# A change to a kernel

A Trainium2 kernel in raw Bass. Each change is traced through the code before it is run; then its result is given, and at the end why.

## The inputs

From the reference program:

~~~python
kernel_name = 'mk_flamingo_gated_d1_seqx_r2_5c27f4'
~~~

The reference program's inputs, by name, type and shape:

~~~text
x: float32 [32, 512, 512]
ctx_1024: float32 [32, 512, 512]
g_xattn: float32 [1]
g_ffn: float32 [1]
L0_xattn_igate_w: float32 [8, 1536]
L0_xattn_igate_b: float32 [8]
L0_xattn_fgate_w: float32 [8, 1536]
L0_xattn_fgate_b: float32 [8]
L0_xattn_out_w: float32 [512]
L0_ffn_Wr: float32 [512, 8]
L0_ffn_br: float32 [8]
L0_ffn_W_up: float32 [4, 512, 1365]
L0_ffn_b_up: float32 [4, 1365]
L0_ffn_W_down: float32 [8, 1365, 512]
L0_ffn_b_down: float32 [8, 512]
~~~

## The kernel

This version passes the check below. Parts that the changes do not touch are left out, as marked.

~~~python
import numpy as np
import concourse.bass as bass
from concourse import mybir
from concourse.alu_op_type import AluOpType as ALU
from contextlib import ExitStack
FP32 = mybir.dt.float32
FP32R = mybir.dt.float32r
BF16 = mybir.dt.bfloat16
FP16 = mybir.dt.float16
U16 = mybir.dt.uint16
I32 = mybir.dt.int32
U32 = mybir.dt.uint32
ACT = mybir.ActivationFunctionType
AX = mybir.AxisListType
P = 128
E_DIM = 512
TILES = 4
SEQ = TILES * P
HEADS = 8
DH = E_DIM // HEADS
PAIRS = HEADS // 2
CH = E_DIM // P
VW = DH + 1
NEXP = 8
FDIM = int(E_DIM * 4 * (2.0 / 3.0))
FCH = -(-FDIM // P)
FLAST = FDIM - (FCH - 1) * P
SPARE = P - FLAST
LAID = 2 * FLAST - SPARE
XW = E_DIM + NEXP
QD = 32
# ... lines 32 to 34 left out
XBUF = 5
VBUF = 2
CRING = 3
class Line:
    def __init__(self, sem):
        self.sem, self.n = sem, 0
    def inc(self, instruction, by=1):
        instruction.then_inc(self.sem, by)
        self.n += by
        return self.n
class Chain:
    def __init__(self, eng, sem):
        self.eng, self.line = eng, Line(sem)
    def __call__(self, instruction):
        self.eng.wait_ge(self.line.sem, self.line.inc(instruction))
def spread(ap, axis, n):
    ap = ap.unsqueeze(axis)
    return ap.to_broadcast([n if i == axis else s for i, s in enumerate(ap.shape)])
def newton_rsqrt(step, eng, y, v, t):
# ... lines 54 to 60 stand in the diff
    xf_v = dram["xf"].rearrange("(b j p) w -> b p j w", j=TILES, p=P)
    ident, identb, ones = consts["ident"], consts["identb"], consts["ones"]
    with ExitStack() as ctx:
        def sb(name, shape, dt=FP32):
            return ctx.enter_context(nc.sbuf_tensor(name, shape, dt))
        def pb(name, shape, dt=FP32):
            return ctx.enter_context(nc.psum_tensor(name, shape, dt))
        def sem(name):
            return ctx.enter_context(nc.semaphore(name))
        xs = sb("xs", [P, XBUF, TILES, E_DIM])
# ... lines 71 to 73 left out
        xfT = sb("xfT", [P, CH, SEQ])
        qT = sb("qT", [P, 2, CH, SEQ])
        kT = sb("kT", [P, 2, CH, SEQ])
        xfb = sb("xfb", [P, TILES, E_DIM])
        C = sb("C", [P, CRING * 2, SEQ])
        qw = sb("qw", [P, 2, SEQ - P])
        uv = sb("uv", [P, TILES - 1, HEADS, VW])
        S = sb("S", [P, TILES - 1, PAIRS, VW])
# ... lines 82 to 85 left out
        low = sb("low", [P, P]); cs = sb("cs", [P, P]); rise = sb("rise", [P, P]); fall = sb("fall", [P, P])
        wt = sb("wt", [P, P]); nr = sb("nr", [P, P])
        ends = sb("ends", [P, 2, TILES]); prior = sb("prior", [P, 2, TILES]); steps = sb("steps", [P, 2, HEADS])
# ... lines 89 to 93 left out
        Wr = sb("Wr", [P, CH, QD]); br = sb("br", [P, 1]); Wo = sb("Wo", [P, E_DIM])
# ... lines 95 to 99 left out
        lt = sb("lt", [P, TILES, NEXP]); mx = sb("mx", [P, TILES]); sx = sb("sx", [P, TILES]); ex = sb("ex", [P, TILES, NEXP])
        gwr = C[0:16, 0:3, :].rearrange("g n e -> g (n e)")
        draft = C[:, 4:6, :].rearrange("k a (h s) -> k (a h) s", s=P)
        T = [pb("T0", [P, SEQ]), pb("T1", [P, SEQ])]
        EX = pb("EX", [P, 2, SEQ])
        QK = pb("QK", [P, 2, SEQ])
        A = pb("A", [P, 2, TILES, P])
        names = ("tfull ta td clear ldw q lnv lnl gg rr xf2 gi gs ls cs xt xp nm nz xm into zx gx "
                 "ee dd qk cc af an sq sr x2 x2v lex smx hs vc uv "
# ... lines 109 to 117 stand in the diff
            b1, b2, b4, b5 = i - 1, i - 2, i - 4, i - 5
            plan = [("qw", b2, 0, "dve", 1), ("q", b1, 0, "act", 0), ("st", b2, 0, "dve", 1), ("k", b1, 0, "act", 0), ("st", b2, 1, "dve", 1),
                    ("q", b1, 1, "act", 0), ("st", b2, 2, "dve", 1), ("k", b1, 1, "act", 0),
                    ("qw", b2, 1, "dve", 1), ("q", b1, 2, "act", 0), ("k", b1, 2, "act", 1), ("q", b1, 3, "act", 0), ("lg", b5, 0, "act", 1),
                    ("k", b1, 3, "act", 0),
                    ("qw", b2, 2, "dve", 0), ("lt", b5, 0, "dve", 0), ("shift", b1, 0, "dve", 0), ("qw", b2, 3, "dve", 0),
                    ("xfT", b4, 0, "act", 0), ("gates", b1, 0, "dve", 1),
                    ("xfT", b4, 1, "act", 0), ("xfT", b4, 2, "act", 0), ("turn", b1, 0, "dve", 1), ("xfT", b4, 3, "act", 0)]
            return [f for f in plan if live(f[1])]
        number, bank, freed, ahead, counts, latest = {}, {}, {}, {}, {"act": 0, "dve": 0}, {}
        for i in range(NB + 5):
# ... lines 129 to 142 left out
        def wait_filled(eng, kind, b, k):
            eng.wait_ge(s["tfull"], number[kind, b, k] + 1)
# ... lines 145 to 150 left out
        def weigh_heads(step, eng, b, tiles):
            scale = rr[:, 0:N1].rearrange("p (j h) -> p j h", h=HEADS)
            for j in range(tiles.start, tiles.stop):
                n = nsb[:, b % 2, j, :, 0:DH]
                ins = eng.tensor_tensor(n, n, spread(scale[:, j, :], 2, DH), ALU.mult)
            step(ins)
        def weigh_columns(step, eng, b, tiles):
            for j in range(tiles.start, tiles.stop):
                n = nsb[:, b % 2, j, :, 0:DH]
                ins = eng.tensor_tensor(n, n, Wo[:, :].rearrange("p (h d) -> p h d", d=DH), ALU.mult)
            step(ins)
            for j in range(tiles.start, tiles.stop):
                xb = xs[:, b % XBUF, j, :].rearrange("p (h d) -> p h d", d=DH)
                ins = eng.tensor_tensor(xb, xb, nsb[:, b % 2, j, :, 0:DH], ALU.add)
            return ins
        with nc.Block() as block:
            @block.sync
            def _(sp):
                def store_x2(b):
                    if 0 <= b < NB:
                        wait_x2(sp, b)
                        sp.dma_start(out_v[b], xs[:, b % XBUF, :, :]).then_inc(s_xst[b % XBUF], 16)
                def store_rows(b):
                    if 0 <= b < NB:
                        sp.wait_ge(s["xf2"], b + 1)
                        sp.dma_start(xf_v[b][:, :, 0:E_DIM], xfb[:, :, :]).then_inc(s_rows, 16)
                def store_probabilities(b):
                    if 0 <= b < NB:
                        sp.wait_ge(s["smx"], b + 1)
                        sp.dma_start(xf_v[b][:, :, E_DIM:XW], sm_all[:, b * TILES:(b + 1) * TILES, :]).then_inc(s_probs, 16)
                sp.dma_start(xs[:, 0, :, :], x_v[0]).then_inc(s_xl[0], 16)
                sp.dma_start(kraw[:, 0, :, :], c_v[0]).then_inc(s_cd[0], 16)
                sp.wait_ge(s["clear"], 1)
                sp.dma_start(gwr[0:8, :], io["igw"]).then_inc(s["ldw"], 16)
                sp.dma_start(gwr[8:16, :], io["fgw"]).then_inc(s["ldw"], 16)
                for row in range(0, P, HEADS):
                    bias = io["fgb"] if row % QD < 2 * HEADS else io["igb"]
                    sp.dma_start(gbias[row:row + HEADS, :], bias.unsqueeze(1)).then_inc(s["ldw"], 16)
                for j in range(TILES):
                    sp.dma_start(br[QD * j:QD * j + NEXP, :], io["br"].unsqueeze(1)).then_inc(s["ldw"], 16)
                sp.dma_start(Wr[:, :, 0:NEXP], io["Wr"].rearrange("(c p) n -> p c n", p=P)).then_inc(s["ldw"], 16)
                sp.dma_start(Wo[:, :], io["outw"].partition_broadcast(P)).then_inc(s["ldw"], 16)
                for b in range(1, min(XBUF, NB)):
                    if b < VBUF:
                        sp.dma_start(kraw[:, b % VBUF, :, :], c_v[b]).then_inc(s_cd[b % VBUF], 16)
                    sp.dma_start(xs[:, b % XBUF, :, :], x_v[b]).then_inc(s_xl[b % XBUF], 16)
                for i in range(NB + 5):
                    if XBUF <= i < NB:
                        sp.wait_ge(s_xst[i % XBUF], 16 * (i // XBUF))
                        sp.wait_ge(s["xf2"], i - XBUF + 1)
                        sp.dma_start(xs[:, i % XBUF, :, :], x_v[i]).then_inc(s_xl[i % XBUF], 16)
                    if VBUF <= i < NB:
                        wait_filled(sp, "st", i - VBUF, TILES - 2)
                        sp.wait_ge(s["vc"], i - VBUF + 1)
                        sp.dma_start(kraw[:, i % VBUF, :, :], c_v[i]).then_inc(s_cd[i % VBUF], 16)
# ... lines 206 to 215 stand in the diff
                for n in range(2):
                    step(pool.memset(vc[:, n, :, :, DH:VW], 1.0))
                def constants():
                    step(pool.memset(draft[:, :, :], 0.0))
                    step(pool.memset(later[:, :], 0.0))
                    for row in range(0, P, HEADS):
                        if row % QD < 2 * HEADS:
                            step(pool.affine_select(out=draft[:, :, :], in_=draft[:, :, :], compare_op=ALU.not_equal, fill=1.0,
                                                    base=-row, pattern=[[-1, HEADS], [0, P]], channel_multiplier=1))
                        if row % QD == 0 and row:
                            step(pool.affine_select(out=later[:, :], in_=later[:, :], compare_op=ALU.not_equal, fill=1.0,
                                                    base=row, pattern=[[-1, P]], channel_multiplier=1))
                    step(pool.tensor_copy(selP[:, :, :], draft[:, :, 0:DH]))
                    step(pool.tensor_scalar(sel[:, :, :], draft[:, :, :], -1.0, None, ALU.mult))
                    step(pool.memset(lows[:, :], 1.0))
                    step(pool.affine_select(out=lows[:, :], in_=lows[:, :], compare_op=ALU.is_ge, fill=0.0,
                                            base=-HEADS, pattern=[[-QD, TILES]], channel_multiplier=1))
                    step(pool.affine_select(out=lows[:, :], in_=lows[:, :], compare_op=ALU.is_ge, fill=0.0,
                                            base=2 * HEADS - 1, pattern=[[QD, TILES]], channel_multiplier=-1))
# ... lines 235 to 237 left out
                    step(pool.affine_select(out=shift[:, :], in_=shift[:, :], compare_op=ALU.not_equal, fill=1.0,
                                            base=-2 * HEADS, pattern=[[-1, P]], channel_multiplier=1))
                    step(pool.memset(own[:, :], 1.0))
                    step(pool.affine_select(out=own[:, :], in_=own[:, :], compare_op=ALU.is_ge, fill=0.0,
                                            base=0, pattern=[[-QD, TILES]], channel_multiplier=1))
                    step(pool.affine_select(out=own[:, :], in_=own[:, :], compare_op=ALU.is_ge, fill=0.0,
                                            base=QD - 1, pattern=[[QD, TILES]], channel_multiplier=-1))
                    step(pool.memset(unseen[:, :], 0.0))
                    step(pool.affine_select(out=unseen[:, :], in_=unseen[:, :], compare_op=ALU.is_ge, fill=-BIG,
                                            base=-QD, pattern=[[-QD, TILES]], channel_multiplier=1))
                    step(pool.memset(spot[:, :, :], 0.0))
                    step(pool.affine_select(out=spot[:, :, :], in_=spot[:, :, :], compare_op=ALU.not_equal, fill=1.0,
                                            base=-QD, pattern=[[-QD, 2], [-1, HEADS]], channel_multiplier=1))
                    step(pool.memset(maskneg[:, :], 0.0))
                    m = maskneg[:, :].rearrange("p (j s) -> p j s", j=TILES)
                    step(pool.affine_select(out=m, in_=m, compare_op=ALU.is_ge, fill=-BIG, base=0,
                                            pattern=[[0, TILES], [1, P]], channel_multiplier=-1))
                    pool.wait_ge(s["ldw"], 24 * 16)
                    pool.wait_ge(tg["sem"], tg["ready"])
                    pool.tensor_scalar(Wo[:, :], Wo[:, :], tg["ap"][:, 0:1], None, ALU.mult).then_inc(s["prep1"], 1)
                    pool.wait_ge(s["prep1"], 1)
                def centred_values(b):
# ... lines 260 to 265 left out
                    for j in range(TILES):
                        ins = pool.tensor_tensor(vc[:, b % 2, j, :, 0:DH], src[:, j, :, :], spread(hs[:, j * HEADS:(j + 1) * HEADS], 2, DH), ALU.subtract)
                    ins.then_inc(s["vc"], 1)
                    pool.wait_ge(s["vc"], b + 1)
                def weigh_v(b):
# ... lines 271 to 273 left out
                    for j in range(TILES - 1):
                        ins = pool.tensor_tensor(uv[:, j, :, :], vc[:, b % 2, j, :, :], spread(tm[:, b % 2, 0, j, :], 2, VW), ALU.mult)
# ... lines 276 to 303 left out
                def turned(kind, b, c):
                    t = filled(act, kind, b, c)
                    act.activation((qT if kind == "q" else kT)[:, b % 2, c, :], t[:, :], ACT.Copy).then_inc(s["ta"], 1)
# ... lines 307 to 451 left out
                pe.wait_ge(consts["sem"], consts["ready"])
# ... lines 453 to 456 left out
                def turn(kind, b, c):
                    src, blocks = (q, None) if kind == "q" else (kraw, b % VBUF)
                    t = fill(pe, kind, b, c)
                    for j in range(TILES):
                        rows = q[:, j, :] if kind == "q" else kraw[:, b % VBUF, j, :]
                        mm = pe.transpose(t[:, j * P:(j + 1) * P], rows[:, c * P:(c + 1) * P], ident[:, :])
                    mm.then_inc(s["tfull"], 1)
# ... lines 464 to 836 left out
class Weights:
    def __init__(self, nc, io, ctx):
        def sb(name, shape, dt):
            return ctx.enter_context(nc.sbuf_tensor(name, shape, dt))
        self.io = io
        self.up = [sb("up_hi", [P, CH, FDIM], FP32R), sb("up_lo", [P, CH, FDIM], FP32R)]
# ... lines 843 to 848 left out
        self.laid = ctx.enter_context(nc.semaphore("w_laid"))
        self.pieces = weight_pieces()
    def parts(self, m):
        kind, e, a, b = self.pieces[m]
# ... lines 853 to 861 left out
        for c in range(a, b):
            rows = P if c < FCH - 1 else FLAST
# ... lines 864 to 873 left out
    def hi(self, act, m):
        act.wait_ge(*self.due(m))
        for _, raw, hi, _ in self.parts(m):
            ins = act.activation(hi, raw, ACT.Copy)
        ins.then_inc(self.hi_done, 1)
    def lo(self, eng, m):
        eng.wait_ge(self.hi_done, m + 1)
        for _, raw, hi, lo in self.parts(m):
            ins = eng.tensor_tensor(lo, raw, hi.bitcast(FP32), ALU.subtract)
        ins.then_inc(self.lo_done, 1)
    def lay(self, eng, e):
        eng.wait_ge(self.lo_done, self.upto("down", e))
        hi, lo, second = (w.bitcast(FP32) for w in (self.down[0][:, FCH - 1, :], self.down[1][:, FCH - 1, :], self.second[:, :]))
        eng.dma_start(hi[FLAST:P, :], lo[0:SPARE, :]).then_inc(self.laid, 16)
        eng.dma_start(second[0:FLAST, :], hi[0:FLAST, :]).then_inc(self.laid, 16)
        eng.dma_start(second[FLAST:LAID, :], lo[SPARE:FLAST, :]).then_inc(self.laid, 16)
    def upto(self, kind, e):
        return max(m for m, p in enumerate(self.pieces) if p[0] == kind and p[1] <= e) + 1
class Select:
    TOP_BIT = 29
    LOWER = 16
    HUGE = float(1 << 40)
    def __init__(self, nc, ctx, sm_all, slots, ident, K):
        def sb(name, shape, dt=FP32):
# ... lines 898 to 941 stand in the diff
            .then_inc(self.made, 1)
    def product(self, pe, e, i):
        kind, g = self.steps[i]
        bank, pc = self.bank, self.bank[:, 511:512]
        if e or i:
            pe.wait_ge(self.asked, len(self.steps) * e + i)
# ... lines 948 to 954 stand in the diff
        elif kind == "base":
# ... lines 956 to 970 stand in the diff
        self.step(dve.tensor_scalar(self.begun[:, 0:n], row, self.base[:, :], None, ALU.is_ge))
        return dve.scalar_tensor_tensor(out=self.within[g % 2][:, 0:n], in0=row, scalar=self.past[:, :], in1=self.begun[:, 0:n],
                                        op0=ALU.is_lt, op1=ALU.mult)
    def decide(self, dve, e, i):
        kind, g = self.steps[i]
        bank, pc = self.bank, self.bank[:, 511:512]
        if self.step is None:
            self.step = Chain(dve, self.own)
        step = self.step
        halves = self.V[:, :].bitcast(U16)
# ... lines 981 to 1006 stand in the diff
                dve.tensor_scalar(self.same[:, :], self.V[:, :], least, 0.0, ALU.is_equal, ALU.add, accum_out=self.ties[:, :])\
                    .then_inc(self.asked, 1)
                dve.wait_ge(self.asked, len(self.steps) * e + i + 1)
                step(dve.tensor_tensor_scan(self.rank[:, :], self.same[:, :], self.same[:, :], 0.0, ALU.add, ALU.bypass))
        elif kind == "ties":
            step(dve.tensor_scalar(self.need[:, :], pc, -1.0, float(self.K), ALU.mult, ALU.add))
            step(dve.scalar_tensor_tensor(out=self.same[:, :], in0=self.rank[:, :], scalar=self.need[:, :], in1=self.same[:, :], op0=ALU.is_le, op1=ALU.mult))
            step(dve.tensor_tensor(self.over[:, :], self.over[:, :], self.same[:, :], ALU.add))
            step(dve.tensor_tensor_scan(self.rank[:, :], self.over[:, :], self.over[:, :], 0.0, ALU.add, ALU.bypass))
            dve.tensor_copy(self.taken[:, :], self.rank[:, P - 1:P]).then_inc(self.asked, 1)
        elif kind == "base":
            step(dve.tensor_copy(self.base[:, :], pc))
# ... lines 1019 to 1032 stand in the diff
            a, b = self.groups[g][0], self.groups[g][-1] + 1
            dve.tensor_copy(self.slots[:, e * self.KC + a:e * self.KC + b], self.token[:, a:b]).then_inc(self.ids, 1)
# ... lines 1035 to 1043 stand in the diff
    ident = consts["ident"]
    rows_v = dram["xf"]
    out_rows = io["out"].rearrange("b s e -> (b s) e")
    with ExitStack() as ctx:
        def sb(name, shape, dt=FP32):
            return ctx.enter_context(nc.sbuf_tensor(name, shape, dt))
        def sem(name):
            return ctx.enter_context(nc.semaphore("e_" + name))
        xg = sb("xg", [P, 4, XW])
        xT = [sb("xT_hi", [P, CH, BLK], FP32R), sb("xT_lo", [P, CH, BLK], FP32R)]
        mid = [sb("mid_hi", [P, FCH, BLK], FP32R), sb("mid_lo", [P, FCH, BLK], FP32R)]
        z = sb("z", [P, 2, BLK])
        y = sb("y", [P, 4, E_DIM])
        gs = sb("gs", [P, 2, 4])
        bup = sb("bup", [P, NEXP // 2, FCH])
        bdn = sb("bdn", [P, 2, E_DIM])
# ... lines 1060 to 1066 stand in the diff
        order = [FCH - 1] + list(range(FCH - 1))
        turn_of = {f: at for at, f in enumerate(order)}
# ... lines 1069 to 1084 stand in the diff
                full = (FCH - 1) * P
                for m in range(2):
                    weights.load(sp, m)
                with nc.allow_non_contiguous_dma(reason="biases by partition, once"):
                    for g in range(NEXP // 2):
                        sp.dma_start(bup[:, g, 0:FCH - 1], io["bup"][g, 0:full].rearrange("(c p) -> p c", p=P)).then_inc(s["bup"], 16)
                        sp.dma_start(bup[0:FLAST, g, FCH - 1:FCH], io["bup"][g, full:FDIM].unsqueeze(1)).then_inc(s["bup"], 16)
                for m in range(2, first_down):
                    weights.load(sp, m)
                m = first_down
                for e in range(NEXP):
                    if e >= 2:
                        sp.wait_ge(s["y"], 4 * BPE * (e - 1))
                    sp.dma_start(bdn[:, e % 2, :], io["bdown"][e].partition_broadcast(P)).then_inc(s_bd[e % 2], 16)
                    while e + 1 < NEXP and m < weights.upto("down", e + 1):
                        weights.load(sp, m)
                        m += 1
            @block.gpsimd
            def _(pool):
                def gather(n):
                    pool.wait_ge(select.ids, select.listed(n))
                    if n >= 1:
                        pool.wait_ge(s["tfull"], CH * n)
# ... lines 1108 to 1118 stand in the diff
                    for t in range(4):
                        m = 4 * n + t
                        pool.wait_ge(s["y"], m + 1)
                        if n % BPE == 0 and n and t == 0:
                            for u in range(4):
                                pool.wait_ge(s_sc[u], 16 * n)
                        pool.indirect_dma_start(out_rows, bass.IndirectOffsetOnAxis(ap=slots[:, m:m + 1], axis=0),
                                                y[:, t, :], None, compute_op=ALU.add).then_inc(s_sc[t], 16)
                for t in range(4):
                    pool.wait_ge(s_sc[t], 16 * NBLK)
            @block.scalar
# ... lines 1130 to 1136 stand in the diff
                act.wait_ge(s["bup"], 16 * NEXP)
                for c in range(CH):
                    turn_hi(0, c)
                weights.lay(act, 0)
                for n in range(NBLK):
                    e = n // BPE
                    more = down_pieces(n)
                    for at, f in enumerate(order):
                        k, r = FCH * n + at, rows_of(f)
                        act.wait_ge(s["up"], k + 1)
                        if k >= 2:
                            act.wait_ge(s["mid"], k - 1)
                        act.activation(z[0:r, k % 2, :], UP[k % 3][0:r, :], ACT.Silu, bias=bup[0:r, e // 2, f:f + 1]).then_inc(s["z"], 1)
                        if more:
                            weights.hi(act, more.pop(0))
                        if at == 1:
                            act.wait_ge(s["hi"], FCH * n + 1)
                            last = [m_[:, FCH - 1, :].bitcast(FP32) for m_ in mid]
                            act.dma_start(last[0][FLAST:P, :], last[0][0:SPARE, :]).then_inc(s["laid"], 16)
                            act.dma_start(last[1][FLAST:LAID, :], last[0][SPARE:FLAST, :]).then_inc(s["laid"], 16)
                        if at == FCH - 3 and n and n % BPE == 0:
                            weights.lay(act, e)
                    more = up_pieces(n)
                    for t in range(4):
                        if n + 1 < NBLK:
                            turn_hi(n + 1, t)
                        if more:
                            weights.hi(act, more.pop(0))
            @block.tensor
            def _(pe):
# ... lines 1167 to 1195 stand in the diff
                                first = False
                        mm.then_inc(s["up"], 1)
                    if n % BPE == 0:
                        pe.wait_ge(weights.lo_done, weights.upto("down", e))
                    for t in range(4):
                        if n + 1 < NBLK:
                            turn(n + 1, t)
                        m = 4 * n + t
                        if m >= 2:
                            pe.wait_ge(s["yp"], m - 1)
                        first = True
                        for f in range(FCH):
                            if t == 0:
                                pe.wait_ge(s["mid"], FCH * n + turn_of[f] + 1)
# ... lines 1210 to 1212 left out
                            else:
                                parts = [(mid[0][:, f, tt], weights.down[0][:, f, :]),
                                         (mid[1][0:LAID, f, tt], weights.second[0:LAID, :])]
                                if t == 0:
                                    pe.wait_ge(s["laid"], 32 * (n + 1))
                                    pe.wait_ge(weights.laid, 48 * (e + 1))
                            for lhs, rhs in parts:
                                mm = pe.matmul(DN[m % 2][:, :], lhs, rhs, start=first, stop=(f == FCH - 1 and lhs is parts[-1][0]))
                                first = False
                            if f in next_steps(n, t):
                                select.product(pe, e + 1, next_steps(n, t)[f])
                        mm.then_inc(s["dn"], 1)
            @block.vector
            def _(dve):
# ... lines 1227 to 1242 stand in the diff
                    for at, f in enumerate(order):
                        k, r = FCH * n + at, rows_of(f)
                        dve.wait_ge(s["z"], k + 1)
                        dve.tensor_copy(mid[0][0:r, f, :], z[0:r, k % 2, :]).then_inc(s["hi"], 1)
                        dve.wait_ge(s["hi"], k + 1)
                        dve.tensor_tensor(mid[1][0:r, f, :], z[0:r, k % 2, :], mid[0][0:r, f, :].bitcast(FP32), ALU.subtract)\
                            .then_inc(s["mid"], 1)
                        if more:
                            weights.lo(dve, more.pop(0))
                    more = up_pieces(n)
                    if n % BPE == 0:
                        dve.wait_ge(s_bd[e % 2], 16 * (e // 2 + 1))
                    for t in range(4):
# ... lines 1256 to 1264 left out
                        dve.wait_ge(s["dn"], m + 1)
                        if n:
                            dve.wait_ge(s_sc[t], 16 * n)
                        dve.tensor_tensor(y[:, t, :], DN[m % 2][:, :], bdn[:, e % 2, :], ALU.add).then_inc(s["yp"], 1)
                        dve.wait_ge(s["yp"], m + 1)
                        dve.tensor_scalar(y[:, t, :], y[:, t, :], gs[:, n % 2, t:t + 1], None, ALU.mult).then_inc(s["y"], 1)
def program(nc, x, ctx_, g_x, g_f, igw, igb, fgw, fgb, outw, Wr, br, Wup, bup, Wdown, bdown, out):
    NB = x.shape[0]
    NTOK = NB * SEQ
    K = NTOK // NEXP
    io = dict(x=x, ctx=ctx_, igw=igw, igb=igb, fgw=fgw, fgb=fgb, outw=outw, Wr=Wr, br=br,
              Wup=Wup, bup=bup, Wdown=Wdown, bdown=bdown, out=out)
    dram = {
        "xf": nc.dram_tensor("rows_scratch", (NTOK, XW), FP32).ap(),
    }
    with ExitStack() as c:
        def sb(name, shape, dt=FP32):
            return c.enter_context(nc.sbuf_tensor(name, shape, dt))
        ident = sb("ident", [P, P]); ones = sb("ones", [P, P]); identb = sb("identb", [P, P], BF16)
        tgt = sb("tanh_g", [P, 2])
        sm_all = sb("sm_all", [P, NB * TILES, NEXP])
        slots = sb("slots", [P, NEXP * K // P], U32)
        s_con, s_g, s_tg = (c.enter_context(nc.semaphore(n)) for n in ("s_con", "s_g", "s_tg"))
        with nc.Block() as block:
            @block.gpsimd
            def _(pool):
                step = Chain(pool, s_con)
                step(pool.memset(ident[:, :], 0.0))
                step(pool.memset(ones[:, :], 1.0))
                step(pool.affine_select(out=ident[:, :], in_=ident[:, :], compare_op=ALU.not_equal, fill=1.0,
                                        base=0, pattern=[[-1, P]], channel_multiplier=1))
                step(pool.tensor_copy(identb[:, :], ident[:, :]))
            @block.scalar
            def _(act):
                act.dma_start(tgt[:, 0:1], g_x.partition_broadcast(P)).then_inc(s_g, 16)
# ... lines 1300 to 1311 stand in the diff
    import concourse.bacc as bacc
    from concourse.bass_utils import run_bass_kernel_spmd
    nc = bacc.Bacc("TRN2", target_bir_lowering=False, num_devices=1)
    arrays, args = {}, []
    for name in _INS:
        a = np.ascontiguousarray(inputs[name])
        arrays[f"in_{name}"] = a
        args.append(nc.dram_tensor(f"in_{name}", a.shape, mybir.dt.from_np(a.dtype), kind="ExternalInput").ap())
    shape = inputs["x"].shape
# ... lines 1321 to 1324 left out
~~~

## The check

Each version is built for the chip and then run in the instruction-level simulator with its race detector on. The run must end, and the outputs must be finite and agree with the reference within bounds. A version can fail by a data race, a semaphore race, a deadlock, NaN or inf, wrong values, a read of memory that it has not written, or a refusal by the build. The simulator fills memory that was never written with NaN and refuses most reads of bytes that still belong to an earlier tile.

## Change 1, to the kernel above

~~~diff
--- before.py
+++ after.py
@@ -54,7 +54,7 @@
     step(eng.scalar_tensor_tensor(out=t, in0=v, scalar=-0.5, in1=y, op0=ALU.mult, op1=ALU.mult))
     step(eng.tensor_tensor(t, t, y, ALU.mult))
     step(eng.scalar_tensor_tensor(out=y, in0=t, scalar=1.5, in1=y, op0=ALU.add, op1=ALU.mult))
-def attention(nc, io, NB, dram, sm_all, tg, consts):
+def attention(nc, io, NB, dram, sm_all, tg, consts, stored):
     x_v = io["x"].rearrange("b (j p) e -> b p j e", p=P)
     c_v = io["ctx"].rearrange("b (j p) e -> b p j e", p=P)
     out_v = io["out"].rearrange("b (j p) e -> b p j e", p=P)
@@ -109,9 +109,8 @@
                  "dchain achain pchain prep1 prep2 prep3").split()
         s = {n: sem("a_" + n) for n in names}
         s_xl = [sem(f"a_xl{i}") for i in range(XBUF)]
-        s_xst = [sem(f"a_xst{i}") for i in range(XBUF)]
+        s_xst, s_rows, s_probs = stored["x"], stored["rows"], stored["probs"]
         s_cd = [sem(f"a_cd{i}") for i in range(VBUF)]
-        s_rows, s_probs = sem("a_rows"), sem("a_probs")
         def live(b):
             return 0 <= b < NB
         def iteration_fills(i):
@@ -206,10 +205,6 @@
                     store_rows(i - 4)
                     store_probabilities(i - 5)
                     store_x2(i - 3)
-                for n in range(XBUF):
-                    sp.wait_ge(s_xst[n], 16 * len(range(n, NB, XBUF)))
-                sp.wait_ge(s_rows, 16 * NB)
-                sp.wait_ge(s_probs, 16 * NB)
             @block.gpsimd
             def _(pool):
                 step = Chain(pool, s["pchain"])
@@ -898,44 +893,46 @@
             return ctx.enter_context(nc.sbuf_tensor("c_" + name, shape, dt))
         self.sm_all, self.slots, self.ident, self.K = sm_all, slots, ident, K
         self.KC = K // P
-        self.groups = [list(range(a, min(a + 3, self.KC))) for a in range(0, self.KC, 3)]
-        self.steps = [("turn", 0)] + [("upper", k) for k in range(self.TOP_BIT - self.LOWER, -1, -1)] \
-            + [("lower", k) for k in range(self.LOWER - 1, -1, -1)] + [("ties", 0), ("base", 0)] \
+        self.groups = [list(range(a, a + TILES)) for a in range(0, self.KC, TILES)]
+        self.steps = [("turn", 0)] + [("upper", k) for k in range(self.TOP_BIT - self.LOWER - 1, -1, -2)] \
+            + [("lower", k) for k in range(self.LOWER - 2, -1, -2)] + [("ties", 0), ("base", 0)] \
             + [("rows", g) for g in range(len(self.groups))]
         self.V = sb("V", [P, P]); self.key = sb("key", [P, P]); self.beyond = sb("beyond", [P, P])
-        self.hit = sb("hit", [P, P], FP16); self.early = sb("early", [P, 3, P], FP16)
+        self.hit = sb("hit", [P, TILES, P], FP16)
         self.over = sb("over", [P, P]); self.same = sb("same", [P, P]); self.rank = sb("rank", [P, P])
-        self.cand = [sb("cand0", [P, 1]), sb("cand1", [P, 1])]
-        self.ends = sb("ends", [P, 2])
+        self.cand = sb("cand", [P, 3])
+        self.gain = [sb("gain0", [P, 4]), sb("gain1", [P, 4])]; self.gained = sb("gained", [P, 4])
         self.low = sb("low", [P, 1]); self.low32 = sb("low32", [P, 2], I32)
-        self.count = sb("count", [P, 1], BF16); self.tot = sb("tot", [P, 1], BF16); self.ties = sb("ties", [P, 1], BF16)
+        self.count = sb("count", [P, 4], BF16); self.tot = sb("tot", [P, 1], BF16); self.ties = sb("ties", [P, 1], BF16)
         self.taken = sb("taken", [P, 1], BF16)
         self.need = sb("need", [P, 1]); self.base = sb("base", [P, 1]); self.past = sb("past", [P, 1])
-        self.begun = sb("begun", [P, 3 * P], FP16)
-        self.within = [sb("within0", [P, 3 * P], FP16), sb("within1", [P, 3 * P], FP16)]
-        self.places = sb("places", [P, P + 1], FP16)
+        self.begun = sb("begun", [P, TILES * P], FP16)
+        self.within = [sb("within0", [P, TILES * P], FP16), sb("within1", [P, TILES * P], FP16)]
+        self.places = sb("places", [P, P], FP16)
         self.token = sb("token", [P, self.KC])
         self.huge = sb("huge", [P, P], BF16); self.onesb = sb("onesb", [P, P], BF16)
         self.ahead32 = sb("ahead32", [P, P]); self.ahead = sb("ahead", [P, P], BF16)
-        self.less = sb("less", [P, 1])
+        self.less = sb("less", [P, 1]); self.threes = sb("threes", [P, 3])
         self.slot_row = sb("slot_row", [P, K], FP16)
         self.slot_end = sb("slot_end", [P, self.KC])
         self.bank = ctx.enter_context(nc.psum_tensor("c_bank", [P, 512], FP32))
         self.made, self.asked, self.answered, self.own, self.ids = (ctx.enter_context(nc.semaphore("c_" + n)) for n in
                                                                     ("made", "asked", "answered", "own", "ids"))
-        self.MADE = 9
+        self.MADE = 11
         self.step = None
     def constants(self, pool):
         step = Chain(pool, self.made)
         step(pool.memset(self.huge[:, :], self.HUGE))
         step(pool.memset(self.less[:, :], -float(self.K) / P))
         step(pool.memset(self.less[0:1, :], 0.5 - float(self.K) / P))
+        step(pool.memset(self.count[:, 0:1], 1.0))
+        step(pool.iota(self.threes[:, :], pattern=[[1, 3]], base=1, channel_multiplier=0, allow_small_or_imprecise_dtypes=True))
         step(pool.memset(self.ahead32[:, :], 1.0))
         step(pool.tensor_copy(self.onesb[:, :], self.ahead32[:, :]))
         step(pool.affine_select(out=self.ahead32[:, :], in_=self.ahead32[:, :], compare_op=ALU.is_gt, fill=0.0, base=0,
                                 pattern=[[1, P]], channel_multiplier=-1))
         pool.tensor_copy(self.ahead[:, :], self.ahead32[:, :]).then_inc(self.made, 1)
-        pool.iota(self.places[:, P:P + 1], pattern=[[0, 1]], base=0, channel_multiplier=P, allow_small_or_imprecise_dtypes=True)
+        pool.iota(self.places[:, P - 1:P], pattern=[[0, 1]], base=0, channel_multiplier=P, allow_small_or_imprecise_dtypes=True)
         pool.iota(self.slot_end[:, :], pattern=[[P, self.KC]], base=1, channel_multiplier=1, allow_small_or_imprecise_dtypes=True)\
             .then_inc(self.made, 1)
         pool.iota(self.slot_row[:, :], pattern=[[1, self.K]], base=0, channel_multiplier=0, allow_small_or_imprecise_dtypes=True)\
@@ -948,7 +945,7 @@
         if kind == "turn":
             mm = pe.transpose(bank[:, 0:P], self.sm_all[:, :, e], self.ident[:, :])
         elif kind in ("upper", "lower"):
-            mm = pe.matmul(pc, self.huge[:, :], self.count[:, :], start=True, stop=True)
+            mm = pe.matmul(bank[:, 508:512], self.huge[:, :], self.count[:, :], start=True, stop=True)
         elif kind == "ties":
             pe.matmul(pc, self.onesb[:, :], self.tot[:, :], start=True, stop=False)
             mm = pe.matmul(pc, self.ahead[:, :], self.ties[:, :], start=False, stop=True)
@@ -956,15 +953,17 @@
             mm = pe.matmul(pc, self.ahead[:, :], self.taken[:, :], start=True, stop=True)
         else:
             for j in range(len(self.groups[g])):
-                mm = pe.matmul(bank[:, j * (P + 1):(j + 1) * (P + 1)], self.within[g % 2][:, j * P:(j + 1) * P], self.places[:, :],
+                mm = pe.matmul(bank[:, j * P:(j + 1) * P], self.within[g % 2][:, j * P:(j + 1) * P], self.places[:, :],
                                start=True, stop=True)
         mm.then_inc(self.answered, 1)
-    def reach(self, dve, values, cand, bit):
-        dve.tensor_scalar(self.hit[:, :], values, cand[:, :], self.less[:, :], ALU.is_ge, ALU.add, accum_out=self.count[:, :])\
-            .then_inc(self.asked, 1)
-        half = float(1 << (bit - 1)) if bit else 0.0
-        dve.tensor_scalar(self.ends[:, 0:1], cand[:, :], -half if bit else -1.0, None, ALU.add)
-        self.step(dve.tensor_scalar(self.ends[:, 1:2], cand[:, :], half, None, ALU.add))
+    def reach(self, dve, values, known, bit):
+        self.step(dve.tensor_scalar(self.cand[:, :], self.threes[:, :], float(1 << bit), known[:, 0:1], ALU.mult, ALU.add))
+        for j in range(3):
+            ins = dve.tensor_scalar(self.hit[:, j, :], values, self.cand[:, j:j + 1], self.less[:, :], ALU.is_ge, ALU.add,
+                                    accum_out=self.count[:, j + 1:j + 2])
+        ins.then_inc(self.asked, 1)
+        dve.memset(known[:, 1:4], float(1 << bit)).then_inc(self.own, 1)
+        self.step.line.n += 1
     def lie_within(self, dve, g):
         first, n = self.groups[g][0] * P, len(self.groups[g]) * P
         row = self.slot_row[:, first:first + n]
@@ -981,26 +980,28 @@
         upper, lower = halves[:, 1:2 * P:2], halves[:, 0:2 * P:2]
         dve.wait_ge(self.answered, len(self.steps) * e + i + 1)
         if kind == "turn":
-            step(dve.memset(self.cand[0][:, :], float(1 << (self.TOP_BIT - self.LOWER))))
+            step(dve.memset(self.gain[0][:, :], 0.0))
             step(dve.tensor_copy(self.V[:, :], bank[:, 0:P]))
             if e == 0:
-                dve.wait_ge(self.made, 3)
-            self.reach(dve, upper, self.cand[0], self.TOP_BIT - self.LOWER)
+                dve.wait_ge(self.made, 5)
+            self.reach(dve, upper, self.gain[0], self.steps[i + 1][1])
         elif kind in ("upper", "lower"):
-            old, new = self.cand[(i - 1) % 2], self.cand[i % 2]
-            step(dve.tensor_scalar(new[:, :], pc, self.ends[:, 0:1], self.ends[:, 1:2], ALU.max, ALU.min))
+            old, new = self.gain[(i - 1) % 2], self.gain[i % 2]
+            dve.wait_ge(self.own, step.line.n)
+            step(dve.scalar_tensor_tensor(out=self.gained[:, :], in0=bank[:, 508:512], scalar=0.0, in1=old[:, :], op0=ALU.max, op1=ALU.min,
+                                          accum_out=new[:, 0:1]))
             if g:
-                self.reach(dve, upper if kind == "upper" else self.key[:, :], new, g - 1)
+                self.reach(dve, upper if kind == "upper" else self.key[:, :], new, g - 2)
             elif kind == "upper":
-                dve.tensor_copy(self.low[:, :], new[:, :])
-                step(dve.scalar_tensor_tensor(out=self.key[:, :], in0=upper, scalar=new[:, :], in1=lower, op0=ALU.is_equal, op1=ALU.mult))
-                step(dve.tensor_scalar(self.beyond[:, :], upper, new[:, :], float((1 << self.LOWER) - 1), ALU.is_gt, ALU.mult))
-                step(dve.memset(new[:, :], float(1 << (self.LOWER - 1))))
+                dve.tensor_copy(self.low[:, :], new[:, 0:1])
+                step(dve.scalar_tensor_tensor(out=self.key[:, :], in0=upper, scalar=new[:, 0:1], in1=lower, op0=ALU.is_equal, op1=ALU.mult))
+                step(dve.tensor_scalar(self.beyond[:, :], upper, new[:, 0:1], float((1 << self.LOWER) - 1), ALU.is_gt, ALU.mult))
+                step(dve.memset(new[:, :], 0.0))
                 step(dve.tensor_tensor(self.key[:, :], self.key[:, :], self.beyond[:, :], ALU.add))
-                self.reach(dve, self.key[:, :], new, self.LOWER - 1)
+                self.reach(dve, self.key[:, :], new, self.LOWER - 2)
             else:
                 step(dve.tensor_scalar(self.low32[:, 0:1], self.low[:, :], float(1 << self.LOWER), None, ALU.mult))
-                step(dve.tensor_copy(self.low32[:, 1:2], new[:, :]))
+                step(dve.tensor_copy(self.low32[:, 1:2], new[:, 0:1]))
                 step(dve.tensor_tensor(self.low32[:, 0:1], self.low32[:, 0:1], self.low32[:, 1:2], ALU.bitwise_or))
                 least = self.low32[:, 0:1].bitcast(FP32)
                 step(dve.tensor_scalar(self.over[:, :], self.V[:, :], least, 0.0, ALU.is_gt, ALU.add, accum_out=self.tot[:, :]))
@@ -1019,14 +1020,14 @@
             if e == 0:
                 dve.wait_ge(self.made, self.MADE)
             step(dve.tensor_tensor(self.past[:, :], self.base[:, :], self.rank[:, P - 1:P], ALU.add))
-            step(dve.tensor_scalar(self.places[:, 0:P], self.rank[:, :], self.base[:, :], None, ALU.add))
+            step(dve.tensor_scalar(self.places[:, 0:P - 1], self.rank[:, 0:P - 1], self.base[:, :], None, ALU.add))
             self.lie_within(dve, 0).then_inc(self.asked, 1)
             dve.wait_ge(self.asked, len(self.steps) * e + i + 1)
             step(self.lie_within(dve, 1))
         else:
             for j, b in enumerate(self.groups[g]):
-                at = j * (P + 1)
-                ins = dve.tensor_scalar(self.early[:, j, :], bank[:, at:at + P], self.slot_end[:, b:b + 1], bank[:, at + P:at + P + 1],
+                at = j * P
+                ins = dve.tensor_scalar(self.hit[:, j, 0:P - 1], bank[:, at:at + P - 1], self.slot_end[:, b:b + 1], bank[:, at + P - 1:at + P],
                                         ALU.is_lt, ALU.add, accum_out=self.token[:, b:b + 1])
             ins.then_inc(self.asked, 1)
             dve.wait_ge(self.asked, len(self.steps) * e + i + 1)
@@ -1035,9 +1036,8 @@
             if g + 2 < len(self.groups):
                 step(self.lie_within(dve, g + 2))
     def listed(self, n):
-        e, last = n * TILES // self.KC, (n * TILES + TILES - 1) % self.KC
-        return len(self.groups) * e + last // 3 + 1
-def experts(nc, io, dram, sm_all, slots, weights, tg, consts, NTOK, K):
+        return n + 1
+def experts(nc, io, dram, sm_all, slots, weights, tg, consts, stored, NTOK, K):
     BLK = 4 * P
     BPE = K // BLK
     NBLK = NEXP * BPE
@@ -1060,7 +1060,8 @@
         UP = [ctx.enter_context(nc.psum_tensor(f"UP{n}", [P, BLK], FP32)) for n in range(3)]
         DN = [ctx.enter_context(nc.psum_tensor(f"DN{n}", [P, E_DIM], FP32)) for n in range(2)]
         T = [ctx.enter_context(nc.psum_tensor(f"TT{n}", [P, BLK], FP32)) for n in range(2)]
-        s = {n: sem(n) for n in "bup rows up z hi mid dn yp y tfull thi tlo gs dve laid".split()}
+        s = {n: sem(n) for n in "bup up z hi mid dn yp y tfull thi tlo gs dve laid".split()}
+        s_rows = [sem(f"rows{n}") for n in range(4)]
         s_sc = [sem(f"sc{n}") for n in range(4)]
         s_bd = [sem(f"bd{n}") for n in range(2)]
         select = Select(nc, ctx, sm_all, slots, ident, K)
@@ -1069,16 +1070,24 @@
         def rows_of(f):
             return P if f < FCH - 1 else FLAST
         first_down = weights.upto("down", 0)
+        def turned(n, c):
+            return (T + DN)[c] if n == 0 else T[c % 2]
         def down_pieces(n):
             e = n // BPE
             return [] if n % BPE or e == 0 else list(range(weights.upto("down", e) - (FCH + 1) // 2, weights.upto("down", e)))
         def up_pieces(n):
             e = (n + 1) // BPE
             return list(range(weights.upto("up", e) - CH, weights.upto("up", e))) if (n + 1) % BPE == 0 and e % 2 == 0 and e < NEXP else []
-        SELECT_AT = (2, 4, 6, 8)
+        SELECT_AT = (2, 7)
+        light = len(select.steps) - BPE
         def next_steps(n, t):
-            e, first = n // BPE + 1, ((n % BPE) * 4 + t) * len(SELECT_AT)
-            return {f: first + j for j, f in enumerate(SELECT_AT) if e < NEXP and first + j < len(select.steps)}
+            e, at = n // BPE + 1, ((n % BPE) * 4 + t) * 2
+            if e == NEXP:
+                return {}
+            if at < light:
+                return {f: at + j for j, f in enumerate(SELECT_AT) if at + j < light}
+            rows = {light: (0, 1), light + 2: (2,), light + 4: (3,)}.get(at, ())
+            return {f: light + g for f, g in zip(SELECT_AT, rows)}
         with nc.Block() as block:
             @block.sync
             def _(sp):
@@ -1108,11 +1117,15 @@
                         pool.wait_ge(s["gs"], n)
                     for t in range(4):
                         pool.indirect_dma_start(xg[:, t, :], None, rows_v, bass.IndirectOffsetOnAxis(
-                            ap=slots[:, 4 * n + t:4 * n + t + 1], axis=0)).then_inc(s["rows"], 16)
+                            ap=slots[:, 4 * n + t:4 * n + t + 1], axis=0)).then_inc(s_rows[t], 16)
                 select.constants(pool)
                 for m in range(first_down):
                     weights.lo(pool, m)
+                pool.wait_ge(stored["rows"], 16 * (NTOK // SEQ))
+                pool.wait_ge(stored["probs"], 16 * (NTOK // SEQ))
                 gather(0)
+                for k in range(XBUF):
+                    pool.wait_ge(stored["x"][k], 16 * len(range(k, NTOK // SEQ, XBUF)))
                 for n in range(NBLK):
                     if n + 1 < NBLK:
                         gather(n + 1)
@@ -1130,7 +1143,7 @@
             def _(act):
                 def turn_hi(n, c):
                     act.wait_ge(s["tfull"], CH * n + c + 1)
-                    act.activation(xT[0][:, c, :], T[c % 2][:, :], ACT.Copy).then_inc(s["thi"], 1)
+                    act.activation(xT[0][:, c, :], turned(n, c)[:, :], ACT.Copy).then_inc(s["thi"], 1)
                 for m in range(first_down):
                     weights.hi(act, m)
                 act.preload_act_table_set("silu_and_others")
@@ -1167,29 +1180,39 @@
                 def turn(n, c):
                     k = CH * n + c
                     if c == 0:
-                        pe.wait_ge(s["rows"], 64 * (n + 1))
-                    if k >= 2:
+                        for t in range(4):
+                            pe.wait_ge(s_rows[t], 16 * (n + 1))
+                    if k >= CH:
                         pe.wait_ge(s["tlo"], k - 1)
                     for t in range(4):
                         mm = pe.transpose(T[c % 2][:, t * P:(t + 1) * P], xg[:, t, c * P:(c + 1) * P], ident[:, :])
                     mm.then_inc(s["tfull"], 1)
                 for i in range(len(select.steps)):
                     if i == 1:
-                        pe.wait_ge(select.made, 7)
+                        pe.wait_ge(select.made, 5)
+                    if select.steps[i][0] == "ties":
+                        pe.wait_ge(select.made, 9)
                     select.product(pe, 0, i)
-                for c in range(CH):
-                    turn(0, c)
+                for t in range(4):
+                    pe.wait_ge(s_rows[t], 16)
+                    for c in range(CH):
+                        mm = pe.transpose(turned(0, c)[:, t * P:(t + 1) * P], xg[:, t, c * P:(c + 1) * P], ident[:, :])
+                        if t == 3:
+                            mm.then_inc(s["tfull"], 1)
                 for n in range(NBLK):
                     e = n // BPE
                     if n % BPE == 0:
                         pe.wait_ge(weights.lo_done, weights.upto("up", e))
-                    pe.wait_ge(s["tlo"], CH * (n + 1))
+                    if n:
+                        pe.wait_ge(s["tlo"], CH * (n + 1))
                     for at, f in enumerate(order):
                         k, r = FCH * n + at, rows_of(f)
                         if k >= 3:
                             pe.wait_ge(s["z"], k - 2)
                         first = True
                         for c in range(CH):
+                            if n == 0 and at == 0:
+                                pe.wait_ge(s["tlo"], c + 1)
                             for wa, xa in ((0, 0), (0, 1), (1, 0)):
                                 mm = pe.matmul(UP[k % 3][0:r, :], weights.up[wa][:, c, f * P:f * P + r], xT[xa][:, c, :],
                                                start=first, stop=(c == CH - 1 and wa == 1))
@@ -1227,16 +1250,17 @@
                 def turn_lo(n, c):
                     k = CH * n + c
                     dve.wait_ge(s["thi"], k + 1)
-                    dve.tensor_tensor(xT[1][:, c, :], T[c % 2][:, :], xT[0][:, c, :].bitcast(FP32), ALU.subtract).then_inc(s["tlo"], 1)
+                    dve.tensor_tensor(xT[1][:, c, :], turned(n, c)[:, :], xT[0][:, c, :].bitcast(FP32), ALU.subtract).then_inc(s["tlo"], 1)
                 def gate(n):
                     e = n // BPE
-                    dve.wait_ge(s["rows"], 64 * (n + 1))
+                    for t in range(4):
+                        dve.wait_ge(s_rows[t], 16 * (n + 1))
                     dve.tensor_scalar(gs[:, n % 2, :], xg[:, :, E_DIM + e], tg["ap"][:, 1:2], None, ALU.mult).then_inc(s["gs"], 1)
                 for i in range(len(select.steps)):
                     select.decide(dve, 0, i)
-                gate(0)
                 for c in range(CH):
                     turn_lo(0, c)
+                gate(0)
                 for n in range(NBLK):
                     e = n // BPE
                     more = down_pieces(n)
@@ -1300,12 +1324,14 @@
                 act.dma_start(tgt[:, 1:2], g_f.partition_broadcast(P)).then_inc(s_g, 16)
                 act.wait_ge(s_g, 32)
                 act.activation(tgt[:, :], tgt[:, :], ACT.Tanh).then_inc(s_tg, 1)
+        stored = dict(x=[c.enter_context(nc.semaphore(f"a_xst{i}")) for i in range(XBUF)],
+                      rows=c.enter_context(nc.semaphore("a_rows")), probs=c.enter_context(nc.semaphore("a_probs")))
         consts = dict(ident=ident, identb=identb, ones=ones, sem=s_con, ready=4)
         tg = dict(sem=s_tg, ready=1, ap=tgt)
-        attention(nc, io, NB, dram, sm_all, tg, consts)
+        attention(nc, io, NB, dram, sm_all, tg, consts, stored)
         with ExitStack() as wctx:
             weights = Weights(nc, io, wctx)
-            experts(nc, io, dram, sm_all, slots, weights, tg, consts, NTOK, K)
+            experts(nc, io, dram, sm_all, slots, weights, tg, consts, stored, NTOK, K)
 _INS = ["x", "ctx_1024", "g_xattn", "g_ffn", "L0_xattn_igate_w", "L0_xattn_igate_b", "L0_xattn_fgate_w", "L0_xattn_fgate_b",
         "L0_xattn_out_w", "L0_ffn_Wr", "L0_ffn_br", "L0_ffn_W_up", "L0_ffn_b_up", "L0_ffn_W_down", "L0_ffn_b_down"]
 def kernel(**inputs):
~~~

### Trace

1. The hunks in order.
 - `attention` takes `stored`. `s_xst`, `s_rows`, `s_probs` now come from `program`.
 - The sync block of `attention` loses its closing waits on those three.
 - `Select`: groups of 4 instead of 3, two bits per step, `cand` [P,3], `gain` two of [P,4], `count` [P,4], `hit` [P,4,P], `places` [P,P], `threes`, `MADE` 11.
 - `product` and `reach`: bank columns 508:512, rows at stride P.
 - `decide`: `gain` replaces `cand`; `listed` returns `n + 1`.
 - `experts`: four `s_rows`, `turned` using T and DN for block 0, new `next_steps`, waits on `stored` in gpsimd, later `tlo` waits, `gate(0)` moved.
 - `program` creates `stored`.

2. Step list. Upper bits run 12,10..0 (7 steps), lower 14,12..0 (8). With the turn, ties and base that makes 18. The mapping `{light: (0, 1), light + 2: (2,), light + 4: (3,)}` serves four groups, so K=2048, KC=16, BPE=4, 22 steps and light=18. `at` runs 0,2..30. Values 0 to 16 give steps 0 to 17, 18 gives steps 18 and 19, 20 gives 20, 22 gives 21. Each step appears once, in order.

3. Does `listed(n)=n+1` match? Each group of four slot columns increments `ids` once, and block n uses columns 4n..4n+3. Block 4 needs ids 5, the first group of expert 1, made at n=2, t=1. `gather(4)` is issued at n=3. It closes.

4. Two-bit search. In turn, `gain[0]` is zeroed; `reach` makes cand = 1,2,3 times 2^12 plus column 0. Column 0 of `count` is 1.0, so the matmul gives 128 × 2^40 there, and max/min leaves the old value. The other columns give either 0 or 2^12. With an add accumulation, `new[:,0:1]` is the old value plus the bits reached. `old` at i=1 is gain[0], `new` is gain[1]; at i=7 `new` is gain[1], zeroed, and i=8 reads gain[1]. The alternation holds. The accumulation operation of `scalar_tensor_tensor` is not fixed by the Trainium skill; no printed line contradicts an add.

5. Ordering of `known[:,1:4]`. The memset has `.then_inc(self.own, 1)` and `line.n += 1`; the reader waits `dve.wait_ge(self.own, step.line.n)`. The three `hit` instructions signal on the last only; VectorE is strict FIFO by the Trainium skill's tensor engine page, and PE waits on `asked`. The next write of `count` follows `answered`. These accesses are ordered.

6. Legality. The new instruction reads one PSUM tensor (`bank[:, 508:512]`) and one SBUF tensor, which VectorE permits. Four row matmuls fill 4·128=512 columns, exactly one bank; none accumulates onto another, so clearing bits is harmless. `places` column 127 holds 128·p, exact in FP16 (at most 16256). The dropped last rank is never below `slot_end` inside its own partition, because `past` bounds the slot. The 127-column comparison keeps the count.

7. Constants. Increments of `made`: huge 1, less 2 and 3, count 4, threes 5, ahead32 6, onesb 7, select 8, ahead 9, slot_end 10, slot_row 11. DVE waits 5 before `reach`; PE waits 5 at i=1 and 9 at ties; MADE is 11. All agree.

8. Block 0 transposes. `turned(0,c)` gives T0, T1, DN0, DN1. PE issues t-major and increments `tfull` at t==3, four times. ACT and DVE read the same banks. The first up group waits `tlo` 1..4, so DN is drained before m=0. `turn(1,0)` has k=4, waits tlo 3; T0 was freed at 1. `turn(1,1)` waits 4. `gate(0)` after `turn_lo` needs only s_rows 16, and `gather(1)` waits gs 1 and tfull 4. There is no cycle.

9. `s_rows[t]` reaches 16 per block and tile. `gather(n+1)` is issued after tfull and gs of block n, when PE and DVE have passed their waits. No foreign increments satisfy a wait.

10. Removed waits, the DRAM side. The gather of `rows_v` follows `pool.wait_ge(stored["rows"], ...)` and the probabilities wait. The accumulating scatter into `out` follows waits on every `stored["x"][k]`. Both DRAM hazards close.

11. Removed waits, the SBUF side. Is the source of a store still intact? `sp.dma_start(out_v[b], xs[:, b % XBUF, :, :])` reads `xs`; only a later load with i<NB waits on its `s_xst`, so the last five stores have no waiter left in `attention`. `attention`'s ExitStack then closes, freeing `xs`, and `with ExitStack() as wctx: weights = Weights(...)` allocates next. `xs` was the first allocation of `attention` (5·4·512·4 = 40960 bytes per partition); `up_hi` and `up_lo` are the first of `Weights` (4·1365·4 = 21840 each). Both begin from the same allocation state, so with scoped reuse `up_hi` covers slots 0, 1 and part of 2, and `up_lo` the rest.

12. Who orders the writes of `up_hi` after those reads? ACT does `weights.hi(act, m)` after `act.wait_ge(*self.due(m))`, a weight load's semaphore. GpSimd writes `up_lo` after `hi_done`. Its `stored` waits come only after `for m in range(first_down): weights.lo(pool, m)`, and ACT never waits on `stored`. The loads are issued by SP after the stores, but the Trainium skill's DMA page says completion is not FIFO per issuing engine. A barrier at the end of the Block would order engines, not an uncollected DMA.

13. Could another chain order them? The last probabilities store waits `smx`, which follows the compute on `x2`, not the completion of the `xs` store. That makes the store likely to have landed in time, but gives no edge. `xfb` of the last batch likewise is freed with `s_rows` unmet; its wait is on gpsimd before `gather(0)`, which later readers and writers partly inherit. Of these chains none covers the `xs` reads against `up_hi`.

14. Weighing. Search, bank layout, counters and DRAM ordering close. The one open point is the DMA read of `xs` against ACT's write of `up_hi` at the same bytes, though unlikely to corrupt values. It would vanish only if the Block's end drained DMA queues or the detector ordered one queue's DMAs. The forecast is a data race.

Verdict before the run: it fails with a data race (chance of passing: 42 in 100).

### Result

The version passed the check. It also gave the right result on a Trainium2 chip.

## Why change 1 passed

A near version failed with a data race:

~~~text
RaceCondition: Single-core race (core 0)
READ(c_ahead) without proper synchronization with prior op WRITE(c_ahead) which is Pool instruction #684, but this READ is only synchronized with Pool instructions through #682.
Prior Instruction I-21260 :  PL TensorCopy wait:S[c_made]>=8 out=[dt.bfloat16@c_ahead_set:[[128, 128], [1, 128]]] in=[dt.float32@c_ahead32_set:[[128, 128], [1, 128]]]  update:S[c_made]++1
[cut]
~~~

From that version to this one:

~~~diff
--- before.py
+++ after.py
@@ -1190,5 +1190,7 @@
                 for i in range(len(select.steps)):
                     if i == 1:
-                        pe.wait_ge(select.made, 7)
+                        pe.wait_ge(select.made, 5)
+                    if select.steps[i][0] == "ties":
+                        pe.wait_ge(select.made, 9)
                     select.product(pe, 0, i)
                 for t in range(4):
~~~

The easiest place to break was the count on `made`. `constants` gains two chained instructions, the memset of `count[:, 0:1]` and the iota into `threes`. The order is now `huge` 1, `less` 2 and 3, `count` 4, `threes` 5, `ahead32` 6, `onesb` 7, the affine_select 8, `ahead` 9. In the earlier kernel `ahead` was 7, so one `pe.wait_ge(select.made, 7)` covered it.

PE now needs `huge` and `count` for the first search product, so 5 suffices. The "ties" product reads `onesb` and `ahead`, and `pe.wait_ge(select.made, 9)` stands before it.

The near version kept 7. Its message names the write of `c_ahead`, Pool #684, a TensorCopy with `wait:S[c_made]>=8`, as the ninth increment would have. The reader is synchronized only through #682, two back: increment 7. The rule, that a wait must reach the count of the last producer that it is to cover, comes from the code and is confirmed by the message.

The removed store waits drew no report. The DRAM hazards are closed by the `stored` waits on gpsimd. For reuse of the bytes of `xs`, ACT writes `up_hi` only after `act.wait_ge(*self.due(m))`, the semaphore of a weight load that SP issued after the stores. The version was also right on a chip.

The trace in hindsight. Steps 12 and 13 found no edge that orders ACT's write of `up_hi` after the stores' reads of `xs`. The verdict rested on this, and the data race that step 14 forecast did not appear. What the printed code shows is that the `stored` semaphores are created in `program` and outlive `attention`, and that the DRAM consumers wait on them; it shows no race by itself, and step 14 itself named conditions that would remove it.

Step 7 counted `made` correctly and closed the real risk, but did not point out that the old 7 had covered `ahead` and that two inserted instructions moved it to 9. Step 5 leaned on FIFO order for three accumulator writes that only the last one signals, and the passing run bears it out. The passing version has no fault that its run reports.

To carry over. When instructions are inserted into a chain that counts on one semaphore, recount every wait on it against the producer of each operand read after that wait. A fault that depends on what a block's end does with outstanding DMAs needs that behaviour established first.
